# A change to a kernel

A Trainium2 kernel in Tile. Each change is traced through the code before it is run; then its result is given, and at the end why.

## The inputs

From the reference program:

~~~python
kernel_name = 'mk_gps_d1_gnn_r8_bff6d9'
~~~

The reference program's inputs, by name, type and shape:

~~~text
x: float32 [384, 1024]
src: int32 [12288]
dst: int32 [12288]
edge_type_5: int32 [12288]
L0_gnn_edge_type_weights: float32 [4]
L0_gnn_wq: float32 [1024, 1024]
L0_gnn_bq: float32 [1024]
L0_gnn_wk: float32 [1024, 1024]
L0_gnn_bk: float32 [1024]
L0_gnn_wv: float32 [1024, 1024]
L0_gnn_bv: float32 [1024]
L0_gnn_wiq: float32 [1024, 1024]
L0_gnn_biq: float32 [1024]
L0_gnn_wik: float32 [1024, 1024]
L0_gnn_bik: float32 [1024]
L0_gnn_wiv: float32 [1024, 1024]
L0_gnn_biv: float32 [1024]
L0_gnn_wo: float32 [1024, 1024]
L0_gnn_bo: float32 [1024]
L0_mix_Wq: float32 [1024, 1024]
L0_mix_bq: float32 [1024]
L0_mix_Wk: float32 [1024, 1024]
L0_mix_bk: float32 [1024]
L0_mix_Wv: float32 [1024, 1024]
L0_mix_bv: float32 [1024]
L0_mix_Wo: float32 [1024, 1024]
L0_mix_bo: float32 [1024]
L0_ffn_base_W: float32 [1024, 1024]
L0_ffn_base_b: float32 [1024]
L0_ffn_disc_mu: float32 [8, 1024]
L0_ffn_disc_sigma: float32 [8, 1024]
L0_ffn_down_W: float32 [8, 1024, 64]
L0_ffn_down_b: float32 [8, 64]
L0_ffn_up_W: float32 [8, 64, 1024]
L0_ffn_up_b: float32 [8, 1024]
L0_ffn_conv_W: float32 [8, 1024, 1024]
L0_ffn_conv_b: float32 [8, 1024]
~~~

## The kernel

This version passes the check below.

~~~python
from contextlib import ExitStack
import numpy as np
import concourse.bass as bass
import concourse.tile as tile
from concourse import mybir
from concourse.masks import make_identity
F32 = mybir.dt.float32
F32R = mybir.dt.float32r
I32 = mybir.dt.int32
AF = mybir.ActivationFunctionType
ALU = mybir.AluOpType
AX = mybir.AxisListType
PSUM = bass.MemoryType.PSUM
DRAM = bass.MemoryType.DRAM
N = 384
D = 1024
E = 12288
NC = E // 128
H = 16
NE = 8
R = 64
KC = D // 128
TC = N // 128
WAVE = 4
EPS = 1e-5
NOEDGE = -8e30
MATS = ["mix_q", "mix_k", "mix_v", "mix_o", "wv", "wiv", "wq", "wk", "wiq", "wik", "wo", "base"]
BIAS_COLS = ["mix_bq", "mix_bk", "mix_bv", "bv", "bq", "bk", "biq", "bik", "biv"]
def bcast_rows(ap, offset, n, parts=128):
    return bass.AP(tensor=ap.tensor, offset=ap.offset + offset, ap=[[0, parts], [1, n]])
def gps_layer(tc, A, out):
    nc = tc.nc
    stack = ExitStack()
    pool = lambda name, bufs, **kw: stack.enter_context(tc.tile_pool(name=name, bufs=bufs, **kw))
    bc = lambda ap: ap.bitcast(F32)
    main = pool("main", 1)
    wp = pool("wp", 6)
    dram = pool("dram", 1, space=DRAM)
    psA = pool("psA", 2, space=PSUM)
    psS = pool("psS", 2, space=PSUM)
    psT = pool("psT", 2, space=PSUM)
    psO = pool("psO", 2, space=PSUM)
    def bank(p, name):
        return p.tile([128, 512], F32, tag="b", name=name)
    units = []
    for i in range(KC):
        units += [("mix_q", i), ("mix_k", i), ("mix_v", i)]
    units += [("mix_o", k) for k in range(KC)]
    for m in ["wv", "wiv", "wq", "wk"]:
        units += [(m, k) for k in range(KC)]
    for j in range(KC):
        units += [("wiq", j), ("wik", j)]
    units += [("wo", k) for k in range(KC)]
    pos = {u: i for i, u in enumerate(units)}
    ready = {}
    def split(hi, lo, src):
        nc.scalar.copy(hi, src)
        nc.vector.tensor_tensor(lo, src, bc(hi), op=ALU.subtract)
    def load_unit(src, key, pool_=wp, tags=("wh", "wl"), bufs=None):
        raw = wp.tile([128, D], F32, tag="raw", name="raw", bufs=2)
        nc.sync.dma_start(raw, src)
        wh = pool_.tile([128, D], F32R, tag=tags[0], name="wh", bufs=bufs)
        wl = pool_.tile([128, D], F32R, tag=tags[1], name="wl", bufs=bufs)
        split(wh, wl, raw)
        ready[key] = (wh, wl)
    nxt = [0]
    def prefetch(upto):
        while nxt[0] < len(units) and nxt[0] <= upto:
            m, k = units[nxt[0]]
            load_unit(A["W"][MATS.index(m) * KC + k], units[nxt[0]])
            nxt[0] += 1
    def unit(m, k, ahead=4):
        prefetch(pos[(m, k)] + ahead)
        return ready[(m, k)]
    nc.scalar.preload_act_table_set("natural_log_exp_and_others")
    x = main.tile([128, TC, D], F32, name="x")
    for t, e in enumerate([nc.sync, nc.scalar, nc.gpsimd]):
        e.dma_start(x[:, t], A["x"][t * 128:(t + 1) * 128])
    prefetch(1)
    bcol = main.tile([128, len(BIAS_COLS), KC], F32, name="bcol")
    nc.scalar.dma_start(bcol, A["bcol"].rearrange("p (b k) -> p b k", k=KC))
    bias = lambda name, k: bcol[:, BIAS_COLS.index(name), k:k + 1]
    ident = main.tile([128, 128], F32, name="ident")
    make_identity(nc, ident)
    ones_f = main.tile([128, 128], F32, name="ones_f")
    nc.vector.memset(ones_f, 1.0)
    hsum = main.tile([128, 128], F32R, name="hsum")
    nc.vector.tensor_copy(hsum, ones_f)
    for r in range(2):
        nc.vector.tensor_scalar(hsum[r * 64:r * 64 + 64, (1 - r) * 64:(2 - r) * 64],
                                ones_f[r * 64:r * 64 + 64, :64], 0.0, None, op0=ALU.mult)
    eps = main.tile([128, 1], F32, name="eps")
    nc.vector.memset(eps, EPS)
    mask = main.tile([128, TC, N], F32, name="mask")
    xnh = main.tile([128, KC, N], F32R, tag="xoh", name="xnh")
    xnl = main.tile([128, KC, N], F32R, tag="xol", name="xnl")
    def rstd_of(var, sp, tag):
        ln = sp.tile([128, 1], F32, tag="ln" + tag, name="ln")
        nc.scalar.activation(ln, var, AF.Ln, bias=eps, scale=1.0)
        y = sp.tile([128, 1], F32, tag="y" + tag, name="y")
        nc.scalar.activation(y, ln, AF.Exp, scale=-0.5)
        ve = sp.tile([128, 1], F32, tag="ve" + tag, name="ve")
        nc.vector.tensor_scalar(ve, var, EPS, -0.5, op0=ALU.add, op1=ALU.mult)
        z = sp.tile([128, 1], F32, tag="z" + tag, name="z")
        nc.vector.scalar_tensor_tensor(z, y, ve, y, op0=ALU.mult, op1=ALU.mult)
        r = sp.tile([128, 1], F32, tag="r" + tag, name="r")
        nc.vector.scalar_tensor_tensor(r, z, 1.5, y, op0=ALU.add, op1=ALU.mult)
        return r
    def layernorm(src, dst, sp, tag=""):
        st = sp.tile([128, 2, 6], F32, tag="st" + tag, name="st")
        for c in range(2):
            nc.vector.bn_stats(st[:, c], src[:, c * 512:(c + 1) * 512])
        mv = sp.tile([128, 2], F32, tag="mv" + tag, name="mv")
        nc.vector.bn_aggr(mv, st)
        r = rstd_of(mv[:, 1:2], sp, tag)
        nc.vector.tensor_scalar(dst, src, mv[:, 0:1], r, op0=ALU.subtract, op1=ALU.mult)
    def transpose_tile(src, t, hi, lo, each=None):
        for g in range(2):
            pt = bank(psT, "ptx")
            for q in range(4):
                nc.tensor.transpose(pt[:, q * 128:(q + 1) * 128], src[:, (g * 4 + q) * 128:(g * 4 + q + 1) * 128], ident)
            p3 = pt.rearrange("p (q n) -> p q n", q=4)
            hd = hi[:, g * 4:g * 4 + 4, t * 128:(t + 1) * 128]
            nc.scalar.copy(hd, p3)
            nc.vector.tensor_tensor(lo[:, g * 4:g * 4 + 4, t * 128:(t + 1) * 128], p3, bc(hd), op=ALU.subtract)
            if each is not None:
                each(g, t, p3)
    def s_steps(ps, m, i, xh, xl, wide=N):
        wh, wl = unit(m, i)
        wh = wh.rearrange("p (k o) -> p k o", k=KC)
        wl = wl.rearrange("p (k o) -> p k o", k=KC)
        for k in range(KC):
            nc.tensor.matmul(ps[:, :N], lhsT=wh[:, k], rhs=xh[:, k], start=(k == 0), stop=False)
            nc.tensor.matmul(ps[:, :N], lhsT=wh[:, k], rhs=xl[:, k], start=False, stop=False)
            nc.tensor.matmul(ps[:, :N], lhsT=wl[:, k], rhs=xh[:, k], start=False, stop=(k == KC - 1))
            yield
    def drain(gen):
        for _ in gen:
            pass
    def m_step(ps, w, xh, xl, k, t, start, stop):
        wh, wl = w
        ts = slice(t * 128, (t + 1) * 128)
        for hf in range(2):
            hs = slice(hf * 512, (hf + 1) * 512)
            nc.tensor.matmul(ps[hf], lhsT=xh[:, k, ts], rhs=wh[:, hs], start=start, stop=False)
            nc.tensor.matmul(ps[hf], lhsT=xh[:, k, ts], rhs=wl[:, hs], start=False, stop=False)
        for hf in range(2):
            hs = slice(hf * 512, (hf + 1) * 512)
            nc.tensor.matmul(ps[hf], lhsT=xl[:, k, ts], rhs=wh[:, hs], start=False, stop=stop)
    def m_banks():
        return [[bank(p, "pm") for _ in range(2)] for p in (psA, psS, psO)]
    def m_type(m, xh, xl, done, tail=3):
        ps = m_banks()
        for k in range(KC - tail):
            w = unit(m, k)
            for t in range(TC):
                m_step(ps[t], w, xh, xl, k, t, k == 0, False)
            if k % 2 == 0:
                mask_go(1)
        ws = [unit(m, k, ahead=3) for k in range(KC - tail, KC)]
        for t in range(TC):
            for k in range(KC - tail, KC):
                m_step(ps[t], ws[k - KC + tail], xh, xl, k, t, k == 0, k == KC - 1)
            done(t, ps[t])
    def evac_s(ps, name, k, hi, lo):
        nc.scalar.activation(hi, ps[:, :N], AF.Identity, bias=bias(name, k), scale=1.0)
        nc.vector.scalar_tensor_tensor(lo, ps[:, :N], bias(name, k), bc(hi), op0=ALU.add, op1=ALU.subtract)
    table = dram.tile([N * N, 1], F32, name="table")
    mstack = ExitStack()
    mp = mstack.enter_context(tc.tile_pool(name="mp", bufs=2, side="right"))
    def mask_steps():
        ewb = mp.tile([128, 4], F32, name="ewb", bufs=1)
        nc.gpsimd.dma_start(ewb, bcast_rows(A["ew"], 0, 4))
        eT = mp.tile([128, 3, NC], I32, name="eT", bufs=1)
        nc.gpsimd.dma_start(eT, A["eT"].rearrange("p (a c) -> p a c", a=3))
        sp = mp.tile([128, 4, 4], F32, name="sp", bufs=1)
        nc.vector.tensor_scalar(sp[:, 0], ewb, -1.0, None, op0=ALU.mult)
        nc.vector.tensor_tensor(sp[:, 0], sp[:, 0], ewb, op=ALU.min)
        nc.scalar.activation(sp[:, 1], sp[:, 0], AF.Exp)
        nc.scalar.activation(sp[:, 2], sp[:, 1], AF.Ln, bias=1.0, scale=1.0)
        nc.vector.scalar_tensor_tensor(sp[:, 3], ewb, 0.0, sp[:, 2], op0=ALU.max, op1=ALU.add)
        w8 = mp.tile([128, 4], F32, name="w8", bufs=1)
        nc.vector.tensor_scalar(w8, sp[:, 3], 8.0, None, op0=ALU.mult)
        key = mp.tile([128, NC], F32, name="key", bufs=1)
        nc.vector.scalar_tensor_tensor(key, eT[:, 0], float(N), eT[:, 1], op0=ALU.mult, op1=ALU.add)
        typ = mp.tile([128, NC], F32, name="typ", bufs=1)
        nc.vector.tensor_copy(typ, eT[:, 2])
        val = mp.tile([128, NC], F32, name="val", bufs=1)
        tmp = mp.tile([128, NC], F32, name="tmp", bufs=1)
        nc.vector.tensor_scalar(val, typ, 0.0, w8[:, 3:4], op0=ALU.is_le, op1=ALU.mult)
        for t in range(4):
            nc.vector.tensor_scalar(tmp, typ, float(t + 1), w8[:, t:t + 1],
                                    op0=ALU.is_equal if t < 3 else ALU.is_ge, op1=ALU.mult)
            nc.vector.tensor_add(val, val, tmp)
        yield
        init = mp.tile([128, TC * N], F32, name="init", bufs=1)
        nc.gpsimd.memset(init, NOEDGE)
        w3 = mp.tile([128, 1], F32, name="w3", bufs=1)
        nc.vector.tensor_copy(w3, w8[:, 3:4])
        nc.gpsimd.dma_start(table.rearrange("(p m) o -> p (m o)", p=128), init)
        for t in range(TC):
            diag = bass.AP(tensor=table.tensor, offset=table.offset + t * 128 * (N + 1), ap=[[N + 1, 128], [1, 1]])
            nc.gpsimd.dma_start(diag, w3)
        up = mp.tile([128, WAVE * 128], F32, name="up", bufs=1)
        nc.gpsimd.memset(up, 1.0)
        nc.gpsimd.affine_select(up[:, :128], up[:, :128], pattern=[[1, 128]], base=0, channel_multiplier=-1,
                                compare_op=ALU.is_gt, fill=0.0)
        yield
        dep = mybir.DependencyInfo(mybir.DependencyClass.Sync, mybir.DependencyReason.DATA)
        dup = mp.tile([128, NC], F32, name="dup", bufs=1)
        idx = mp.tile([128, NC], I32, name="idx", bufs=1)
        prev = []
        for wv in range(NC // WAVE):
            gs = slice(wv * WAVE, (wv + 1) * WAVE)
            rs = mp.tile([128, 2, WAVE * 128], I32, name="rs")
            for i, n in enumerate(["src", "dst"]):
                nc.sync.dma_start(rs[:, i], bcast_rows(A[n], wv * WAVE * 128, WAVE * 128))
            rk = mp.tile([128, WAVE * 128], F32, name="rk", bufs=1)
            nc.vector.scalar_tensor_tensor(rk, rs[:, 0], float(N), rs[:, 1], op0=ALU.mult, op1=ALU.add)
            junk = mp.tile([128, WAVE * 128], F32, name="junk", bufs=1)
            for c in range(WAVE):
                L = (WAVE - c) * 128
                g = wv * WAVE + c
                nc.vector.scalar_tensor_tensor(junk[:, :L], rk[:, c * 128:], key[:, g:g + 1], up[:, :L],
                                               op0=ALU.is_equal, op1=ALU.mult, accum_out=dup[:, g:g + 1])
            nc.vector.scalar_tensor_tensor(idx[:, gs], dup[:, gs], float(N * N), key[:, gs], op0=ALU.mult, op1=ALU.add)
            cur = []
            for c in range(WAVE):
                g = wv * WAVE + c
                dma = nc.gpsimd.indirect_dma_start(
                    out=table, out_offset=bass.IndirectOffsetOnAxis(ap=idx[:, g:g + 1], axis=0),
                    in_=val[:, g:g + 1], in_offset=None, bounds_check=N * N - 1, oob_is_err=False)
                for o in cur:
                    tc.declare_no_dep(dma.ins, o.ins, reason="one wave writes each cell at most once")
                for o in prev:
                    tc.add_manual_dep(dma.ins, o.ins.name, dep, reason="a later edge wins")
                cur.append(dma)
            prev = cur
            yield
        rd = nc.gpsimd.dma_start(mask, table.rearrange("(t p m) o -> p t (m o)", p=128, t=TC))
        for o in prev:
            tc.add_manual_dep(rd.ins, o.ins.name, dep, reason="the last edges are in")
        yield
    masker = mask_steps()
    def mask_go(n=1):
        for _ in range(n):
            next(masker, None)
    with tc.tile_pool(name="early", bufs=2) as ep:
        xn = ep.tile([128, TC, D], F32, name="xn", bufs=1)
        for t in range(TC):
            layernorm(x[:, t], xn[:, t], ep)
        for t in range(TC):
            transpose_tile(xn[:, t], t, xnh, xnl)
        prefetch(4)
        brow = ep.tile([128, 2, D], F32, name="brow", bufs=1)
        for i in range(2):
            nc.gpsimd.dma_start(brow[:, i], bcast_rows(A["brow"], i * D, D))
        mask_go(2)
        for i in range(2):
            for t in range(TC):
                nc.gpsimd.tensor_tensor(x[:, t], x[:, t], brow[:, i], op=ALU.add)
        mh = main.tile([128, KC, N], F32R, tag="qh", name="mh")
        ml = main.tile([128, KC, N], F32R, tag="ql", name="ml")
        for i in range(KC):
            sq = []
            for m in "qk":
                ps = bank(psA, "ps")
                drain(s_steps(ps, "mix_" + m, i, xnh, xnl))
                s = ep.tile([128, N], F32, tag="sq" + m, name="sq")
                nc.scalar.activation(s, ps[:, :N], AF.Square, bias=bias("mix_b" + m, i), scale=1.0)
                sq.append(s)
            s2 = ep.tile([128, N], F32, name="s2")
            nc.vector.tensor_tensor(s2, sq[0], sq[1], op=ALU.add)
            ex = ep.tile([128, N], F32, name="ex")
            nc.scalar.activation(ex, s2, AF.Exp, scale=-0.5)
            eh = ep.tile([128, N], F32R, name="eh")
            nc.vector.tensor_copy(eh, ex)
            el = ep.tile([128, N], F32R, name="el")
            nc.vector.tensor_tensor(el, ex, bc(eh), op=ALU.subtract)
            pv = bank(psS, "pv")
            drain(s_steps(pv, "mix_v", i, xnh, xnl))
            pc = bank(psO, "pc")
            nc.tensor.matmul(pc[:, :N], lhsT=hsum, rhs=eh, start=True, stop=False)
            nc.tensor.matmul(pc[:, :N], lhsT=hsum, rhs=el, start=False, stop=True)
            vb = ep.tile([128, N], F32, name="vb")
            nc.scalar.activation(vb, pv[:, :N], AF.Identity, bias=bias("mix_bv", i), scale=1.0)
            cv = ep.tile([128, N], F32, name="cv")
            nc.vector.tensor_tensor(cv, vb, pc[:, :N], op=ALU.mult)
            split(mh[:, i], ml[:, i], cv)
            mask_go(1)
        def done_mix(t, ps):
            for hf in range(2):
                xs = x[:, t, hf * 512:(hf + 1) * 512]
                nc.vector.tensor_tensor(xs, ps[hf], xs, op=ALU.add)
        m_type("mix_o", mh, ml, done_mix)
    vstack = ExitStack()
    vk = vstack.enter_context(tc.tile_pool(name="vk", bufs=1))
    vh = vk.tile([128, KC, N], F32R, tag="vh", name="vh")
    vl = vk.tile([128, KC, N], F32R, tag="vl", name="vl")
    vst = vk.tile([128, TC, H, 128], F32R, name="vst")
    def proj(m, b, hi, lo):
        for i in range(KC):
            ps = bank(psA, "ps")
            drain(s_steps(ps, m, i, xnh, xnl))
            evac_s(ps, b, i, hi[:, i], lo[:, i])
            mask_go(1)
    proj("wv", "bv", vh, vl)
    def done_v(t, ps):
        for hf in range(2):
            p3 = ps[hf].rearrange("p (h d) -> p h d", d=64)
            hd = vst[:, t, hf * 8:(hf + 1) * 8, 0:64]
            nc.scalar.copy(hd, p3)
            nc.vector.tensor_tensor(vst[:, t, hf * 8:(hf + 1) * 8, 64:128], p3, bc(hd), op=ALU.subtract)
    m_type("wiv", vh, vl, done_v)
    qh = main.tile([128, KC, N], F32R, tag="qh", name="qh")
    ql = main.tile([128, KC, N], F32R, tag="ql", name="ql")
    proj("wq", "bq", qh, ql)
    kh = vk.tile([128, KC, N], F32R, tag="vh", name="kh")
    kl = vk.tile([128, KC, N], F32R, tag="vl", name="kl")
    proj("wk", "bk", kh, kl)
    mask_go(NC)
    mstack.close()
    oh = main.tile([128, KC, N], F32R, tag="xoh", name="oh")
    ol = main.tile([128, KC, N], F32R, tag="xol", name="ol")
    astack = ExitStack()
    ap = astack.enter_context(tc.tile_pool(name="ap", bufs=2, side="right"))
    def head_steps(h, q2, k2, ot):
        r = slice(64 * (h % 2), 64 * (h % 2) + 64)
        o = slice(64 - 64 * (h % 2), 128 - 64 * (h % 2))
        nm = ap.tile([128, TC], F32, name="nm")
        sm = ap.tile([128, TC], F32, name="sm")
        rc = ap.tile([128, TC], F32, name="rc")
        pn = []
        for n in range(TC):
            ns = slice(n * 128, (n + 1) * 128)
            ps = bank(psS, "psc")
            for i, (a, b) in enumerate([(0, 0), (0, 1), (1, 0)]):
                nc.tensor.matmul(ps[:, :N], lhsT=q2[a][r, ns], rhs=k2[b][r], start=(i == 0), stop=(i == 2))
            p = ap.tile([128, N], F32, tag="p", name="p", bufs=6)
            nc.vector.tensor_tensor_reduce(out=p, in0=ps[:, :N], in1=mask[:, n], scale=-0.125, scalar=3e38,
                                           op0=ALU.add, op1=ALU.min, accum_out=nm[:, n:n + 1])
            nc.scalar.activation(p, p, AF.Exp, bias=nm[:, n:n + 1], scale=-1.0, accum_out=sm[:, n:n + 1])
            nc.vector.reciprocal(rc[:, n:n + 1], sm[:, n:n + 1])
            nc.vector.tensor_scalar(p, p, rc[:, n:n + 1], None, op0=ALU.mult)
            pn.append(p)
            yield
        yield "softmax"
        pT = []
        for mt in range(TC):
            pt = bank(psT, "pt")
            for n in range(TC):
                nc.tensor.transpose(pt[:, n * 128:(n + 1) * 128], pn[n][:, mt * 128:(mt + 1) * 128], ident)
            ph = ap.tile([128, N], F32R, tag="ph", name="ph", bufs=3)
            nc.scalar.copy(ph, pt[:, :N])
            pl = ap.tile([128, N], F32R, tag="pl", name="pl", bufs=4)
            nc.vector.tensor_tensor(pl, pt[:, :N], bc(ph), op=ALU.subtract)
            pT.append((ph, pl))
            yield
        yield "transposed"
        po = bank(psO, "po")
        for mt in range(TC):
            for i in range(2):
                nc.tensor.matmul(po[:, :N], lhsT=vst[:, mt, h], rhs=pT[mt][i], start=(mt == 0 and i == 0),
                                 stop=(mt == TC - 1 and i == 1))
            yield
        bt = ap.tile([128, N], F32, name="bt")
        nc.scalar.copy(bt[r], po[o, :N])
        nc.vector.scalar_tensor_tensor(ot[r], po[r, :N], bias("biv", h // 2)[r], bt[r], op0=ALU.add, op1=ALU.add)
        yield "done"
    def until(gen, stop):
        for s in gen:
            if s == stop:
                return
    def mix_gens(a, b, na=1, nb=1):
        la = lb = True
        while la or lb:
            for _ in range(na):
                if la:
                    s = next(a, "end")
                    la = s is None
            for _ in range(nb):
                if lb:
                    s = next(b, "end")
                    lb = s is None
    def chain(*gens):
        for g in gens:
            yield from g
    def part(gen):
        for s in gen:
            if s is not None:
                return
            yield
    def qk_tiles(m):
        return [ap.tile([128, N], F32R, tag=m + s, name=m + s) for s in "hl"]
    def attention_stages(j, q2, k2):
        ot = ap.tile([128, N], F32, name="ot", bufs=1)
        a = head_steps(2 * j, q2, k2, ot)
        b = head_steps(2 * j + 1, q2, k2, ot)
        def first():
            yield from part(a)
        def second():
            yield from part(b)
            yield from part(a)
            yield from part(a)
        def third():
            yield from part(b)
            yield from part(b)
        def finish():
            split(oh[:, j], ol[:, j], ot)
        return first, second, third, finish
    prev = None
    for j in range(KC):
        q2 = qk_tiles("q")
        k2 = qk_tiles("k")
        for m, dst, bn, src in (("wiq", q2, "biq", (qh, ql)), ("wik", k2, "bik", (kh, kl))):
            ps = bank(psA, "ps")
            mm = s_steps(ps, m, j, *src)
            if prev is None:
                drain(mm)
            elif m == "wiq":
                mix_gens(prev[0](), mm, 1, 2)
            else:
                mix_gens(prev[1](), mm, 1, 1)
                drain(prev[2]())
            evac_s(ps, bn, j, dst[0], dst[1])
        if prev is not None:
            prev[3]()
        prev = attention_stages(j, q2, k2)
    EARLY = 5
    pw = [[bank(psA, "pm") for _ in range(2)]]
    def wo_early():
        for k in range(EARLY):
            m_step(pw[0], unit("wo", k), oh, ol, k, 0, k == 0, False)
            yield
    we = wo_early()
    mix_gens(prev[0](), part(we), 1, 1)
    drain(prev[1]())
    drain(we)
    drain(prev[2]())
    prev[3]()
    pw += [[bank(p, "pm") for _ in range(2)] for p in (psS, psO)]
    for k in range(EARLY):
        for t in (1, 2):
            m_step(pw[t], ready[("wo", k)], oh, ol, k, t, k == 0, False)
    astack.close()
    vstack.close()
    lp = pool("lp", 1)
    x2h = main.tile([128, KC, N], F32R, tag="qh", name="x2h")
    x2l = main.tile([128, KC, N], F32R, tag="ql", name="x2l")
    ds8 = lp.tile([128, 2, NE, KC], F32, name="ds8")
    nc.gpsimd.dma_start(ds8, A["disc"].rearrange("p (a e k) -> p a e k", a=2, e=NE))
    iv = lp.tile([128, NE, KC], F32, name="iv")
    nc.vector.tensor_tensor(iv, ds8[:, 1], ds8[:, 1], op=ALU.mult)
    nc.vector.reciprocal(iv, iv)
    mi = lp.tile([128, NE, KC], F32, name="mi")
    nc.vector.tensor_tensor(mi, ds8[:, 0], iv, op=ALU.mult)
    mmi = lp.tile([128, NE, KC], F32, name="mmi")
    nc.vector.tensor_tensor(mmi, ds8[:, 0], mi, op=ALU.mult)
    iota = lp.tile([128, NE], F32, name="iota")
    for e in range(NE):
        nc.gpsimd.memset(iota[:, e:e + 1], float(e))
    baseb = lp.tile([65, D], F32, name="baseb")
    nc.gpsimd.dma_start(baseb[64:65], A["brow"][2:3])
    sums = lp.tile([128, 2, TC, KC], F32, name="sums")
    def stats(g, t, p3):
        nc.vector.tensor_reduce(sums[:, 0, t, g * 4:g * 4 + 4], p3, axis=AX.X, op=ALU.add)
        s = lp.tile([128, 4, 128], F32, name="sqx", bufs=2)
        nc.scalar.activation(s, p3, AF.Square)
        nc.vector.tensor_reduce(sums[:, 1, t, g * 4:g * 4 + 4], s, axis=AX.X, op=ALU.add)
    def done_wo(t, ps):
        for hf in range(2):
            xs = x[:, t, hf * 512:(hf + 1) * 512]
            nc.vector.tensor_tensor(xs, ps[hf], xs, op=ALU.add)
        xn2 = lp.tile([128, D], F32, name="xn2", bufs=2)
        layernorm(x[:, t], xn2, lp)
        transpose_tile(xn2, t, x2h, x2l, stats)
    for t in range(TC):
        for k in range(EARLY, KC):
            m_step(pw[t], unit("wo", k), oh, ol, k, t, False, k == KC - 1)
        done_wo(t, pw[t])
    m12 = lp.tile([128, 2, KC], F32, name="m12")
    nc.vector.tensor_tensor(m12, sums[:, :, 0], sums[:, :, 1], op=ALU.add)
    nc.vector.tensor_tensor(m12, m12, sums[:, :, 2], op=ALU.add)
    nc.vector.tensor_scalar(m12[:, 0], m12[:, 0], -2.0 / N, None, op0=ALU.mult)
    nc.vector.tensor_scalar(m12[:, 1], m12[:, 1], 1.0 / N, None, op0=ALU.mult)
    t1 = lp.tile([128, NE, KC], F32, name="t1")
    t2 = lp.tile([128, NE, KC], F32, name="t2")
    nc.vector.tensor_tensor(t1, mi, m12[:, 0:1].broadcast_to([128, NE, KC]), op=ALU.mult)
    nc.vector.tensor_tensor(t2, iv, m12[:, 1:2].broadcast_to([128, NE, KC]), op=ALU.mult)
    nc.vector.tensor_tensor(t1, t1, t2, op=ALU.add)
    nc.vector.tensor_tensor(t1, t1, mmi, op=ALU.add)
    le = lp.tile([128, NE], F32, name="le")
    nc.vector.tensor_reduce(le, t1, axis=AX.X, op=ALU.add)
    pls = bank(psT, "pls")
    nc.tensor.matmul(pls[:, :NE], lhsT=ones_f, rhs=le, start=True, stop=True)
    loss = lp.tile([128, NE], F32, name="loss")
    nc.vector.tensor_scalar(loss, pls[:, :NE], 1.0 / D, None, op0=ALU.mult)
    lmin = lp.tile([128, 1], F32, name="lmin")
    nc.vector.tensor_reduce(lmin, loss, axis=AX.X, op=ALU.min)
    cand = lp.tile([128, NE], F32, name="cand")
    nc.vector.tensor_scalar(cand, loss, lmin, float(NE), op0=ALU.is_gt, op1=ALU.mult)
    nc.vector.tensor_tensor(cand, cand, iota, op=ALU.add)
    ef = lp.tile([128, 1], F32, name="ef")
    nc.vector.tensor_reduce(ef, cand, axis=AX.X, op=ALU.min)
    ei = lp.tile([128, 1], I32, name="ei")
    nc.vector.tensor_copy(ei, ef)
    ex_reg = nc.sync.value_load(ei[0:1, 0:1], min_val=0, max_val=NE - 1)
    pick = lambda a: a[bass.ds(ex_reg, 1)]
    for k in range(KC):
        load_unit(A["W"][MATS.index("base") * KC + k], ("base", k), *((wp,) if k < 5 else (lp, ("bh", "bl"), 3)))
    pb = m_banks()
    def base(t):
        for k in range(KC):
            m_step(pb[t], ready[("base", k)], x2h, x2l, k, t, k == 0, False)
    base(0)
    base(1)
    dn = lp.tile([128, KC, R], F32, name="dn")
    nc.sync.dma_start(dn, pick(A["down"]).rearrange("o p (k r) -> p (o k) r", k=KC))
    dbv = lp.tile([R, 1], F32, name="dbv")
    nc.sync.dma_start(dbv, pick(A["downb"]).rearrange("o r u -> (o r) u"))
    dh = lp.tile([128, KC, R], F32R, name="dh")
    dl = lp.tile([128, KC, R], F32R, name="dl")
    split(dh, dl, dn)
    un = lp.tile([128, KC, R + 1], F32, name="un")
    nc.sync.dma_start(un, pick(A["up"]).rearrange("o p (k r) -> p (o k) r", k=KC))
    uh = lp.tile([128, KC, R + 1], F32R, name="uh")
    ul = lp.tile([128, KC, R + 1], F32R, name="ul")
    split(uh, ul, un)
    cb = lp.tile([65, D], F32, name="cb")
    nc.gpsimd.memset(cb[0:64], 0.0)
    nc.sync.dma_start(cb[64:65], pick(A["convb"]))
    nc.vector.tensor_tensor(cb[64:65], cb[64:65], baseb[64:65], op=ALU.add)
    hps = bank(psT, "hps")
    for k in range(KC):
        nc.tensor.matmul(hps[:R, :N], lhsT=dh[:, k], rhs=x2h[:, k], start=(k == 0), stop=False)
        nc.tensor.matmul(hps[:R, :N], lhsT=dh[:, k], rhs=x2l[:, k], start=False, stop=False)
        nc.tensor.matmul(hps[:R, :N], lhsT=dl[:, k], rhs=x2h[:, k], start=False, stop=(k == KC - 1))
    hr = lp.tile([R, N], F32, name="hr")
    nc.scalar.activation(hr, hps[:R, :N], AF.Relu, bias=dbv, scale=1.0)
    hh = lp.tile([R + 1, N], F32R, name="hh")
    hl = lp.tile([R + 1, N], F32R, name="hl")
    nc.vector.tensor_copy(hh[R:R + 1], ones_f[R:R + 1, 0:1].broadcast_to([1, N]))
    nc.vector.tensor_scalar(hl[R:R + 1], bc(hh[R:R + 1]), 0.0, None, op0=ALU.mult)
    split(hh[:R], hl[:R], hr)
    base(2)
    pM = [bank(psT, "pM") for _ in range(2)]
    for k in range(KC):
        load_unit(pick(A["conv"])[:, k * 128:(k + 1) * 128].rearrange("o p d -> (o p) d"), ("conv", k))
        ch, cl = ready[("conv", k)]
        for i, (a, b) in enumerate([(uh, ch), (uh, cl), (ul, ch)]):
            for hf in range(2):
                nc.tensor.matmul(pM[hf][:R + 1], lhsT=a[:, k], rhs=b[:, hf * 512:(hf + 1) * 512],
                                 start=(k == 0 and i == 0), stop=(k == KC - 1 and i == 2))
    mm = lp.tile([R + 1, D], F32, name="mm")
    Mh = lp.tile([R + 1, D], F32R, name="Mh")
    Ml = lp.tile([R + 1, D], F32R, name="Ml")
    for hf in range(2):
        hs = slice(hf * 512, (hf + 1) * 512)
        nc.vector.tensor_tensor(mm[:, hs], pM[hf][:R + 1], cb[:, hs], op=ALU.add)
        split(Mh[:, hs], Ml[:, hs], mm[:, hs])
    for t in range(TC):
        ts = slice(t * 128, (t + 1) * 128)
        ot = lp.tile([128, D], F32, name="ot", bufs=2)
        for hf in range(2):
            hs = slice(hf * 512, (hf + 1) * 512)
            for i, (a, b) in enumerate([(hh, Mh), (hh, Ml), (hl, Mh)]):
                nc.tensor.matmul(pb[t][hf], lhsT=a[:, ts], rhs=b[:, hs], start=False, stop=(i == 2))
            nc.vector.tensor_tensor(ot[:, hs], pb[t][hf], x[:, t, hs], op=ALU.add)
            nc.sync.dma_start(out[ts, hs], ot[:, hs])
    stack.close()
def _rows(w):
    return w.reshape(KC * 128, D)
def _layouts(i):
    s = lambda w: w.reshape(KC, 128, KC, 128).transpose(2, 1, 0, 3)
    g = lambda n: np.asarray(i[n])
    mats = {
        "mix_q": s(g("L0_mix_Wq")), "mix_k": s(g("L0_mix_Wk")), "mix_v": s(g("L0_mix_Wv")), "mix_o": g("L0_mix_Wo"),
        "wv": s(g("L0_gnn_wv").T), "wiv": g("L0_gnn_wiv").T, "wq": s(g("L0_gnn_wq").T), "wk": s(g("L0_gnn_wk").T),
        "wiq": s(g("L0_gnn_wiq").T), "wik": s(g("L0_gnn_wik").T), "wo": g("L0_gnn_wo").T,
        "base": g("L0_ffn_base_W").T,
    }
    W = np.concatenate([np.ascontiguousarray(mats[m]).reshape(KC, 128, D) for m in MATS])
    names = ["L0_" + ("mix_" + b[4:] if b.startswith("mix_") else "gnn_" + b) for b in BIAS_COLS]
    bcol = np.stack([g(n).reshape(KC, 128) for n in names]).transpose(2, 0, 1).reshape(128, -1)
    brow = np.stack([g("L0_mix_bo"), g("L0_gnn_bo"), g("L0_ffn_base_b")])
    col = lambda n: g(n).reshape(NC, 128).T
    eT = np.concatenate([col("src"), col("dst"), col("edge_type_5")], axis=1)
    disc = np.stack([g("L0_ffn_disc_mu"), g("L0_ffn_disc_sigma")]).reshape(2, NE, KC, 128).transpose(3, 0, 1, 2)
    down = g("L0_ffn_down_W").reshape(NE, KC, 128, R).transpose(0, 2, 1, 3).reshape(NE, 128, KC * R)
    up = np.concatenate([g("L0_ffn_up_W"), g("L0_ffn_up_b")[:, None]], axis=1)
    up = up.reshape(NE, R + 1, KC, 128).transpose(0, 3, 2, 1).reshape(NE, 128, KC * (R + 1))
    conv = g("L0_ffn_conv_W").transpose(0, 2, 1)
    return {
        "x": g("x"), "src": g("src"), "dst": g("dst"), "eT": eT, "ew": g("L0_gnn_edge_type_weights"), "W": W,
        "bcol": bcol, "brow": brow, "disc": disc.reshape(128, -1), "down": down,
        "downb": g("L0_ffn_down_b").reshape(NE, R, 1), "up": up, "conv": conv, "convb": g("L0_ffn_conv_b"),
    }
def kernel(**inputs):
    import concourse.bacc as bacc
    from concourse.bass_utils import run_bass_kernel_spmd
    arrays = {"in_" + n: np.ascontiguousarray(a) for n, a in _layouts(inputs).items()}
    nc = bacc.Bacc("TRN2", target_bir_lowering=False, num_devices=1)
    aps = {n[3:]: nc.dram_tensor(n, a.shape, mybir.dt.from_np(a.dtype), kind="ExternalInput").ap()
           for n, a in arrays.items()}
    out = nc.dram_tensor("out", (N, D), F32, kind="ExternalOutput").ap()
    with tile.TileContext(nc) as tc:
        gps_layer(tc, aps, out)
    r = run_bass_kernel_spmd(nc, [arrays], core_ids=[0])
    return r.results[0]["out"]
~~~

## The check

Each version is built for the chip and then run in the instruction-level simulator with its race detector on. The run must end, and the outputs must be finite and agree with the reference within bounds. A version can fail by a data race, a semaphore race, a deadlock, NaN or inf, wrong values, a read of memory that it has not written, or a refusal by the build. The simulator fills memory that was never written with NaN and refuses most reads of bytes that still belong to an earlier tile. Tile gives a tile its slot at its first write; tiles of one tag take their slots in the order in which the code first writes them, while other ready work may be reordered; a deadlock over slots is found when the kernel is built.

## Change 1, to the kernel above

~~~diff
--- before.py
+++ after.py
@@ -12,6 +12,7 @@
 AX = mybir.AxisListType
 PSUM = bass.MemoryType.PSUM
 DRAM = bass.MemoryType.DRAM
+ORDERED = {mybir.EngineType.DVE}
 N = 384
 D = 1024
 E = 12288
@@ -31,6 +32,7 @@
 def gps_layer(tc, A, out):
     nc = tc.nc
     stack = ExitStack()
+    stack.enter_context(tc.manual_schedule(engines=ORDERED))
     pool = lambda name, bufs, **kw: stack.enter_context(tc.tile_pool(name=name, bufs=bufs, **kw))
     bc = lambda ap: ap.bitcast(F32)
     main = pool("main", 1)
~~~

### Trace

1. The diff.
   - Hunk 1 adds `ORDERED = {mybir.EngineType.DVE}`, a module constant naming VectorE.
   - Hunk 2 enters `tc.manual_schedule(engines=ORDERED)` on `stack` before any pool opens. It stays open until `stack.close()` at the end. No tile, shape, bank, tag or index changes; only the order of VectorE's instructions does. The body of `manual_schedule` is not printed. From its name and argument, it keeps VectorE's instructions in the order the code emits them and leaves the other engines to the scheduler.

2. What could an emitted order break? Data dependencies point backwards in the code, so they cannot cycle with it. Slot waits can: a tile's first write waits until the old tile in that slot is released, and the release waits for all of the old tile's accessors. If one accessor is emitted after the new tile's write, the wait points forward. The places to test are therefore tags where a new tile is written before the old one's last use.

3. `wh`/`wl` in `wp` have 6 slots each. In an ordinary step, `unit(m, k)` prefetches to p+4, so units p-1..p+4 are live, which is six. The new one takes the slot of p-2, whose matmuls are already emitted. At the first trip p=0, units 0..4 are loaded. At a middle trip p=10, unit 14 replaces unit 8, which is finished. This closes.

4. In the tail of `m_type`, `ahead=3` with k=5,6,7 loads up to relative unit 10. Units 5..10 are live, again six, and unit 10 replaces unit 4, whose last `m_step` was in the first loop. This closes too.

5. `raw` has 2 slots. A raw tile's readers are the `split` emitted right after it, so the third load waits only on earlier instructions. `rk`, `junk` and `up` in the mask steps are each read before the next wave's write. No forward wait arises there.

6. The `wo` phase uses its units twice. `wo_early` reads wo0..wo4 for t=0 while the last pair's attention runs. Later `m_step(pw[t], ready[("wo", k)], oh, ol, k, t, k == 0, False)` reads wo0..wo4 again for t=1,2. Does any prefetch between them need one of those slots?
   - wik7 with ahead 4 loads wo0..wo3.
   - `unit("wo", 0)` loads wo4.
   - `unit("wo", 1)` loads wo5. Now wo0..wo5 hold all six slots.
   - `unit("wo", 2)` loads wo6, which needs a seventh. The first to be freed is one of wo0..wo4, and each of those waits for its t=1,2 matmuls.

7. Where does wo6's VectorE instruction stand? `mix_gens(prev[0](), part(we), 1, 1)` alternates: head a n=0, wo0; n=1, wo1; n=2, then wo2 with the load of wo6. Its `nc.vector.tensor_tensor(lo, src, bc(hi), op=ALU.subtract)` is the first write of wo6's `wl`. Only after that come `drain(prev[1]())`, which holds head b's softmax and head a's `pl` and `ot` operations, and `drain(prev[2]())`.

8. Can the t=1,2 matmuls run before those later VectorE operations? `pw += [[bank(p, "pm") for _ in range(2)] for p in (psS, psO)]` takes both `psS` banks for t=1. Head b writes its three `psc` tiles into `psS` first, since tiles of one tag are first written in code order. Each is released only after `tensor_tensor_reduce(out=p, in0=ps[:, :N], ...)`, a VectorE operation emitted after wo6's subtract. For t=2, `psO` must likewise be released by the `po` tiles, which the VectorE `scalar_tensor_tensor` into `ot` reads.

9. The loop closes. wo6's subtract waits for a `wl` slot; that waits for wo0's matmuls at t=1,2; those wait for `psS`/`psO` banks; those wait for head b's VectorE operations; and with the pinned order those wait for wo6's subtract. wo6's `hi` copy on ScalarE has the same slot wait, and the subtract reads `hi`, so it offers no escape. Before the change, the later VectorE work could be taken ahead of the blocked subtract.

10. The remaining places, briefly: `base` puts five units into `wp` and three into `bh`/`bl` with 3 slots, and `conv` loads follow `base(2)` in the code. `xoh` and `qh` are rewritten after their last readers. No further forward wait is found.

11. Weighing: no data moves, so values, races and space are not in question. The cycle in step 9 follows from slot counts on every schedule that keeps VectorE's emitted order, and the build finds slot deadlocks. What remains open is the unseen body of `manual_schedule`. The forecast is a deadlock found at build.

Verdict before the run: it deadlocks (chance of passing: 7 in 100).

### Result

The version deadlocked.

~~~text
DeadlockException: Deadlock detected!
Tile pt_4571 (needed by I-4572, InstMatmult from kernel.py::354) is waiting for a slot of tag 'b' of pool 'psT' (bufs=2); all of that tag's slots are held by pt_4555, pt_4563.
Tile wh_4497 (needed by I-4499, InstTensorCopy from kernel.py::59) is waiting for a slot of tag 'wh' (without tag= or offset=, a tile's tag is its name) of pool 'wp' (bufs=6); all of that tag's slots are held by wh_4056, wh_4119, wh_4257, wh_4320, wh_4455, wh_4476.
Tile psc_4546 (needed by I-4547, InstMatmult from kernel.py::340) is waiting for a slot of tag 'b' of pool 'psS' (bufs=2); all of that tag's slots are held by psc_4528, psc_4537.
Tile raw_4929 (needed by I-4930, InstDMACopy from kernel.py::63) is waiting for a slot of tag 'raw' (without tag= or offset=, a tile's tag is its name) of pool 'wp' (bufs=2); all of that tag's slots are held by raw_4495, raw_4507.
If the tiles on a line above must be live at the same time, raise bufs= for their tag or give some of them another tag.
  line 608, in kernel: with tile.TileContext(nc) as tc:
~~~

## Trying a fix

Steps 6 to 9 found it: wh_4497, likely wo6, lacks one of six `wh` slots, while psc_4546 waits for psc_4528 and psc_4537. The cure must keep wo6 and wo7 out of `wo_early`, emitting their subtracts after the t=1,2 matmuls; the pinned order stays.

~~~diff
--- before.py
+++ after.py
@@ -433,5 +433,5 @@
     def wo_early():
         for k in range(EARLY):
-            m_step(pw[0], unit("wo", k), oh, ol, k, 0, k == 0, False)
+            m_step(pw[0], unit("wo", k, ahead=1), oh, ol, k, 0, k == 0, False)
             yield
     we = wo_early()
~~~

With `ahead=1`, k=4 reaches only wo5, so wo0..wo5 fill exactly six slots, wo4 and wo5 replacing the finished wiq7 and wik7. The later loop's `unit("wo", k)` loads wo6 and wo7 after the t=1,2 matmuls, so their waits point backwards. The base loads then replace wo2..wo6, also finished. No space or data changes. A second forward wait that this deadlock hid is the main risk, but none was found. Chance of passing: 90 in 100.

The patched version passed the check.

The build now finishes and the check passes, with VectorE's order still pinned, so the patch cures the fault; the patched version was not run on a chip. It gives up early loads: wo4 and wo5 are emitted later inside `wo_early`, and the raw loads of wo6 and wo7 only after the t=1,2 matmuls. Raising `wp` to eight `wh`/`wl` slots could also break the cycle, but here only if other tiles gave up the space for them, so "must" in the try is too strong; no run tested that.

## Why change 1 failed

The deciding rule comes from the slot rules and the message: a slot wait that holds back an instruction of a pinned engine must not need work emitted later on that same engine. The same early loads stand in the first kernel, where VectorE was free to take later ready work ahead of wo6's subtract, and that freedom protected these lines.

On a chip. The build stops while the instructions are being ordered, so no program exists and nothing reaches a chip.

The trace in hindsight. Steps 6 to 9 decided it.

False in step 6: "wik7 with ahead 4 loads wo0..wo3". wo0 is loaded at wiq6, wo1 at wik6, wo2 at wiq7, so wik7 adds only wo3; the total of six by `unit("wo", 1)` stands.

False in step 5: "`rk`, `junk` and `up` in the mask steps are each read before the next wave's write". `junk` is never read, and `up` is written only before the waves.

Step 8 leaves out `psT`, which the message also lists.

Steps 1 and 9 rest on the unprinted body of `manual_schedule`; the deadlock bears out a kept order. The trace named no second fault, and the patched version showed none.

To carry over. When a change fixes an engine's order, check each instruction on that engine for a slot wait, its own or that of an instruction it needs, whose release depends on work emitted later on the same engine. In a prefetch, count the tiles still to be read a second time.
